# A change to a kernel

A Trainium2 kernel in raw Bass. Each change is traced through the code before it is run; then its result is given, and at the end why.

## The inputs

The reference program's inputs, by name, type and shape:

~~~text
x: float32 [4, 256, 128]
ctx_1024: float32 [4, 64, 128]
mask_BxSxS2_ik0: int32 [4, 256, 64]
mask_SxS2_fk0: float32 [256, 64]
L0_xattn_W_kv: float32 [128, 256]
L0_xattn_b_kv: float32 [256]
L0_xattn_W_q: float32 [128, 128]
L0_xattn_b_q: float32 [128]
L0_xattn_W_o: float32 [128, 128]
L0_xattn_b_o: float32 [128]
L0_ffn_centroids: float32 [16, 128]
L0_ffn_expert_biases: float32 [16]
L0_ffn_Wr: float32 [16, 128, 128]
L0_ffn_br: float32 [16, 128]
L0_ffn_Ws: float32 [2, 128, 128]
L0_ffn_bs: float32 [2, 128]
L1_xattn_ln_gamma: float32 [128]
L1_xattn_ln_beta: float32 [128]
L1_xattn_w_q: float32 [128, 1024]
L1_xattn_w_kv: float32 [128, 2048]
L1_xattn_w_out: float32 [1024, 128]
L1_xattn_b_out: float32 [128]
L1_xattn_gate: float32 [1]
L1_ffn_gate_w: float32 [128, 32]
L1_ffn_shared_gate_w: float32 [128, 256]
L1_ffn_shared_up_w: float32 [128, 256]
L1_ffn_shared_down_w: float32 [256, 128]
L1_ffn_routed_gate_w: float32 [32, 128, 256]
L1_ffn_routed_up_w: float32 [32, 128, 256]
L1_ffn_routed_down_w: float32 [32, 256, 128]
L2_xattn_wq: float32 [128, 128]
L2_xattn_bq: float32 [128]
L2_xattn_wk: float32 [128, 128]
L2_xattn_bk: float32 [128]
L2_xattn_wv: float32 [128, 128]
L2_xattn_bv: float32 [128]
L2_xattn_wo: float32 [128, 128]
L2_xattn_bo: float32 [128]
L2_ffn_g1: float32 [128]
L2_ffn_g2: float32 [128]
L2_ffn_Wq: float32 [128, 128]
L2_ffn_Wkc: float32 [32, 128]
L2_ffn_Wvc: float32 [32, 128]
L2_ffn_Wo: float32 [128, 128]
L2_ffn_Wr: float32 [8, 128]
L2_ffn_expert_bias: float32 [8]
L2_ffn_sW1: float32 [128, 128]
L2_ffn_sW2: float32 [128, 128]
L2_ffn_sW3: float32 [128, 128]
L2_ffn_eW1: float32 [8, 128, 128]
L2_ffn_eW2: float32 [8, 128, 128]
L2_ffn_eW3: float32 [8, 128, 128]
L3_xattn_Wq: float32 [128, 128]
L3_xattn_Wkv: float32 [256, 128]
L3_xattn_Wout: float32 [128, 128]
L3_ffn_centroids: float32 [8, 128]
L3_ffn_ln_g: float32 [8, 128]
L3_ffn_ln_b: float32 [8, 128]
L3_ffn_w1: float32 [8, 128, 512]
L3_ffn_b1: float32 [8, 512]
L3_ffn_w2: float32 [8, 512, 128]
L3_ffn_b2: float32 [8, 128]
~~~

## The kernel

This version passes the check below. Parts that the changes do not touch are left out, as marked.

~~~python
from contextlib import ExitStack
import numpy as np
import concourse.bass as bass
from concourse import mybir
F32 = mybir.dt.float32
BF16 = mybir.dt.bfloat16
I32 = mybir.dt.int32
U32 = mybir.dt.uint32
ALU = mybir.AluOpType
ACT = mybir.ActivationFunctionType
X = mybir.AxisListType.X
P = 128
B, S, D = 4, 256, 128
SC = 64
TILES = B * S // P
H = 16
# ... lines 17 to 22 stand in the diff
LN = (1.0, E5)
LN_LN = (1.0 + E5, E5 * E5)
LN_RMS = (1.0 + E6, E6 * E5)
CONSTS = [("ident", 128), ("count_ge", 128), ("ones", 128), ("headmask16", 16), ("headmask4", 4), ("headmask2", 2), ("pairmask", 2),
          ("cosq", 256), ("sinq", 256), ("rot", 128), ("expdesc", 32), ("token_at", 8), ("tile_end", 7),
          ("expert_at", 32), ("step_at", 40), ("neghalf", 8)]
PATTERNS = [("i64rep", 512), ("neghead16", 1024), ("neghead4", 1024), ("neghead8", 512)]
L0A = [("a0wk", 128), ("a0wv", 128), ("a0wq", 128), ("a0wo", 128), ("a0bv", 128), ("a0bo", 128),
       ("a0bk", 1), ("a0bq", 1)]
# ... lines 32 to 48 left out
    return sum(n for _, n in group)
class Signal:
    def __init__(self, handle):
        self.handle, self.done = handle, 0
class Program:
    def __init__(self, nc, ctx, dram):
        self.nc, self.ctx, self.dram, self.signals = nc, ctx, dram, {}
# ... lines 56 to 63 left out
        for name, group in GROUPS:
# ... lines 65 to 73 left out
            at = 0
# ... lines 75 to 82 left out
        self.ctxT = sb("ctxT", 512)
        self.small = sb("small", 2048)
# ... lines 85 to 92 left out
        self.ps = ctx.enter_context(nc.psum_tensor("ps", [P, 8, BANK], F32))
# ... lines 94 to 96 left out
    def sig(self, name):
        if name not in self.signals:
            self.signals[name] = Signal(self.ctx.enter_context(self.nc.semaphore(name)))
        return self.signals[name]
    def tiles(self, t):
        return t[:, 0:1024].rearrange("p (t d) -> p t d", d=P)
def start_loads(k):
    with k.nc.Block() as block:
        @block.sync
        def _(sp):
            order = dict(k.loads)
            sp.dma_start(order["consts"], k.dram["consts"]).then_inc(k.load_sem["consts"], 16)
            sp.dma_start(order["patterns"], k.dram["patterns"]).then_inc(k.load_sem["patterns"], 16)
            sp.dma_start(k.x[:, :], k.dram["x"]).then_inc(k.load_sem["x"], 16)
            sp.dma_start(k.ctxn[:, :], k.dram["ctx"]).then_inc(k.load_sem["ctx"], 16)
            sp.dma_start(order["l0a"], k.dram["l0a"]).then_inc(k.load_sem["l0a"], 16)
            sp.dma_start(k.maskT0[0:SC, :], k.dram["mask0"]).then_inc(k.load_sem["mask"], 16)
            for half in range(2):
                sp.dma_start(k.maskT3[half * SC:(half + 1) * SC, :], k.dram["mask3"]).then_inc(k.load_sem["mask"], 16)
            for name in ("l0f", "l1a", "l1s"):
                sp.dma_start(order[name], k.dram[name]).then_inc(k.load_sem[name], 16)
            sp.dma_start(k.wmoe[:, 0:EARLY], k.dram["moe1"][:, 0:EARLY]).then_inc(k.load_sem["moe1"], 16)
def constants(k):
    c = k.c
    cast, split, turned = k.sig("cast"), k.sig("split"), k.sig("turned")
    with k.nc.Block() as block:
        @block.vector
        def _(dve):
# ... lines 125 to 133 left out
            rest = k.small[:, 0:256]
# ... lines 135 to 138 left out
            dve.tensor_tensor(rest, k.maskT3, k.mb3[:, 256:512], ALU.subtract).then_inc(split.handle, 1)
# ... lines 140 to 145 left out
        def _(pe):
            pe.wait_ge(k.load_sem["consts"], 16)
            pe.wait_ge(k.load_sem["ctx"], 16)
            for i in range(2):
                pe.transpose(k.ps[:, 0, i * P:(i + 1) * P], k.ctxn[:, i * P:(i + 1) * P],
                             c["ident"]).then_inc(turned.handle, 1)
        @block.scalar
        def _(act):
            act.wait_ge(turned.handle, turned.done + 2)
            v = k.ctxT[:, :].rearrange("p (b two s) -> p b two s", b=B, two=2)
            for i in range(2):
                act.activation(v[:, :, i, :], k.ps[:, 0, 0:256].rearrange("p (b s) -> p b s", b=B), ACT.Copy)
    split.done += 3
    turned.done += 2
def norm_turn(k, outs, turned_src=0, scale=None, bias=None, eps=1e-5, turn_it=True):
# ... lines 161 to 168 left out
    order = [turned_src] + [o for o in range(n) if o != turned_src]
    src = k.tiles(outs[turned_src][0])
    with k.nc.Block() as block:
# ... lines 172 to 196 left out
        def _(pool):
            pool.wait_ge(var.handle, var.done + n)
            half = k.c["neghalf"][:, 0:1].to_broadcast([P, 8 * n])
            pool.tensor_tensor(k.small[:, 96:96 + 8 * n], k.small[:, 64:64 + 8 * n], half, ALU.pow).then_inc(rstd.handle, 1)
        if turn_it:
            @block.tensor
            def _(pe):
                for t in range(TILES):
                    pe.wait_ge(normed.handle, normed.done + t + 1)
                    pe.transpose(k.ps[:, t // 4, (t % 4) * P:(t % 4 + 1) * P], src[:, t, :],
                                 k.c["ident"]).then_inc(turned.handle, 1)
            @block.scalar
            def _(act):
                act.wait_ge(turned.handle, turned.done + 4)
                if scale is None:
                    act.activation(k.xnT[:, 0:512], k.ps[:, 0, :], ACT.Copy)
                else:
                    act.activation(k.xnT[:, 0:512], k.ps[:, 0, :], ACT.Identity, scale=scale,
                                   bias=bias if bias is not None else 0.0)
# ... lines 216 to 222 left out
def rms_turn(k, src, gain, eps):
    step, rstd, normed, turned = k.sig("rms_step"), k.sig("ln_rstd"), k.sig("normed"), k.sig("turned")
    ms, ve, rs = k.small[:, 48:56], k.small[:, 64:72], k.small[:, 72:80]
    sq, dst = k.tiles(k.work), k.tiles(k.xn)
    s3 = k.tiles(src)
    with k.nc.Block() as block:
        @block.vector
        def _(dve):
            dve.tensor_tensor(sq, s3, s3, ALU.mult).then_inc(step.handle, 1)
            dve.wait_ge(step.handle, step.done + 1)
            dve.tensor_reduce(ms, sq, X, ALU.add).then_inc(step.handle, 1)
            dve.wait_ge(step.handle, step.done + 2)
            dve.tensor_scalar(ve, ms, 1.0 / D, eps, ALU.mult, ALU.add).then_inc(step.handle, 1)
            dve.wait_ge(rstd.handle, rstd.done + 1)
            for t in range(TILES):
                dve.tensor_scalar(dst[:, t, :], s3[:, t, :], rs[:, t:t + 1], None, ALU.mult).then_inc(normed.handle, 1)
# ... lines 239 to 241 left out
        def _(pool):
            pool.wait_ge(step.handle, step.done + 3)
            pool.tensor_tensor(rs, ve, k.c["neghalf"], ALU.pow).then_inc(rstd.handle, 1)
        @block.tensor
        def _(pe):
            for t in range(TILES):
                pe.wait_ge(normed.handle, normed.done + t + 1)
                pe.transpose(k.ps[:, t // 4, (t % 4) * P:(t % 4 + 1) * P], dst[:, t, :],
                             k.c["ident"]).then_inc(turned.handle, 1)
        @block.scalar
        def _(act):
            act.wait_ge(turned.handle, turned.done + 4)
            act.activation(k.xnT[:, 0:512], k.ps[:, 0, :], ACT.Identity, scale=gain)
# ... lines 255 to 263 left out
        def _(pe):
            for t in range(TILES):
                pe.transpose(k.ps[:, t // 4, (t % 4) * P:(t % 4 + 1) * P], s3[:, t, :],
                             k.c["ident"]).then_inc(turned.handle, 1)
        @block.scalar
        def _(act):
            act.wait_ge(turned.handle, turned.done + 4)
            act.activation(dst[:, 0:512], k.ps[:, 0, :], ACT.Copy)
        @block.vector
        def _(dve):
            dve.wait_ge(turned.handle, turned.done + 8)
            dve.tensor_copy(dst[:, 512:1024], k.ps[:, 1, :])
# ... lines 276 to 279 left out
class Core:
    def __init__(self, k, heads, hd, keys):
        self.heads, self.hd, self.keys = heads, hd, keys
        self.ct = heads * keys // P
        self.groups = heads * hd // P
        self.cols = self.ct * P
        w, at = k.work, 0
# ... lines 287 to 291 left out
        self.stacked = hd == 8
# ... lines 293 to 297 left out
        else:
# ... lines 299 to 301 left out
            self.kblk = take(B * self.cols).rearrange("p (b n) -> p b n", b=B)
        self.probs = take(2 * self.ct * 256).rearrange("p (r j n) -> p r j n", r=2, j=self.ct)
        if keys == SC:
            self.v = take(B * self.ct * 2 * (hd + 1)).rearrange("p (b j c) -> p b j c", b=B, j=self.ct)
        else:
            self.v = take(TILES * (hd + 1)).rearrange("p (t c) -> p t c", t=TILES)
        self.ot = k.small[:, 1024:1024 + 2 * self.groups * P if self.groups == 1 else 2048]
        self.otw = self.groups * P
        free = self.probs.rearrange("p r j n -> p (r j n)")
# ... lines 311 to 321 stand in the diff
        return self.kblk.rearrange("p b (g h s) -> p b g h s", g=self.groups, s=self.keys)
def cut_in_parts(dve, src, parts, rest, cut):
    dve.tensor_copy(parts[:, 0], src).then_inc(cut.handle, 1)
    dve.wait_ge(cut.handle, cut.done + 1)
    dve.tensor_tensor(rest, src, parts[:, 0], ALU.subtract).then_inc(cut.handle, 1)
    dve.wait_ge(cut.handle, cut.done + 2)
# ... lines 328 to 398 stand in the diff
                sin = c["sinq"][:, None, 0:SC].to_broadcast([P, B, SC])
                cos = c["cosq"][:, None, 0:SC].to_broadcast([P, B, SC])
                dve.wait_ge(rot.handle, rot.done + 1)
                dve.tensor_tensor(tmp, k.ps[:, 1, 0:256].rearrange("p (b s) -> p b s", b=B), sin, ALU.mult)
# ... lines 403 to 446 stand in the diff
    g = a.groups
    halves = [[a.raw[:, h * 512:(h + 1) * 512].rearrange("p (b s) -> p b s", s=S) if rope
               else a.qT[:, 2 * h:2 * h + 2, i, :] for h in range(2)] for i in range(g)]
    with k.nc.Block() as block:
        @block.tensor
        def _(pe):
            for i in range(g):
                for h in range(2):
                    pe.matmul(k.ps[:, 2 * i + h, :], wq[:, i * P:(i + 1) * P], k.xnT[:, h * 512:(h + 1) * 512],
                              start=True, stop=True).then_inc(proj.handle, 1)
            if rope:
                for h in range(2):
                    pe.wait_ge(kept.handle, kept.done + h + 1)
                    pe.matmul(k.ps[:, 4 + h, :], c["rot"], a.raw[:, h * 512:(h + 1) * 512],
                              start=True, stop=True).then_inc(rot.handle, 1)
        @block.scalar
        def _(act):
            for i in range(g):
                for h in range(2):
                    act.wait_ge(proj.handle, proj.done + 2 * i + h + 1)
                    act.activation(halves[i][h], k.ps[:, 2 * i + h, :].rearrange("p (b s) -> p b s", s=S), ACT.Identity,
                                   bias=bq if bq is not None else 0.0).then_inc(kept.handle, 1)
        if row is not None:
            @block.gpsimd
            def _(pool):
                add_row(k, pool, k.x, row)
        if rope:
            @block.vector
            def _(dve):
                sin = c["sinq"][:, None, :].to_broadcast([P, 2, S])
                cos = c["cosq"][:, None, :].to_broadcast([P, 2, S])
                tmp = k.small[:, 0:512].rearrange("p (b s) -> p b s", s=S)
                for h in range(2):
                    q = a.qT[:, 2 * h:2 * h + 2, 0, :]
                    r = a.raw[:, h * 512:(h + 1) * 512].rearrange("p (b s) -> p b s", s=S)
                    dve.wait_ge(kept.handle, kept.done + h + 1)
                    dve.tensor_tensor(q, r, cos, ALU.mult)
                    dve.wait_ge(rot.handle, rot.done + h + 1)
                    if h:
                        dve.wait_ge(step.handle, step.done + 2 * h)
                    dve.tensor_tensor(tmp, k.ps[:, 4 + h, :].rearrange("p (b s) -> p b s", s=S), sin,
                                      ALU.mult).then_inc(step.handle, 1)
                    dve.wait_ge(step.handle, step.done + 2 * h + 1)
                    dve.tensor_tensor(q, q, tmp, ALU.add).then_inc(step.handle, 1)
    proj.done += 2 * g
    kept.done += 2 * g
# ... lines 493 to 505 stand in the diff
            for h in range(2):
                pe.matmul(k.ps[:, h, :], wq, k.xnT[:, h * 512:(h + 1) * 512], start=True,
                          stop=True).then_inc(proj.handle, 1)
# ... lines 509 to 515 stand in the diff
                act.wait_ge(proj.handle, proj.done + h + 1)
                act.activation(raw[h], k.ps[:, h, :], ACT.Identity,
                               bias=bq if bq is not None else 0.0).then_inc(kept.handle, 1)
                if not rope:
                    act.activation(parts[h][:, 0], k.ps[:, h, :], ACT.Identity,
                                   bias=bq if bq is not None else 0.0).then_inc(first.handle, 1)
            for h in range(2):
                if rope:
# ... lines 524 to 534 stand in the diff
            cos = c["cosq"][:, None, :].to_broadcast([P, 2, S])
            tmp = k.small[:, 0:512].rearrange("p (b s) -> p b s", s=S)
            for h in range(2):
                if rope:
                    q = raw[h].rearrange("p (b s) -> p b s", s=S)
                    dve.wait_ge(rot.handle, rot.done + h + 1)
# ... lines 541 to 568 stand in the diff
        rot.done += 2
        step.done += 4
def attend(k, a, mask, scale, wo, dst):
# ... lines 572 to 578 stand in the diff
    with nc.Block() as block:
# ... lines 580 to 588 stand in the diff
                for n in range(banks):
                    out = k.ps[:, banks * (t % slots) + n, :]
                    if a.stacked:
                        for m, (by_key, ident) in enumerate(mask):
                            pe.matmul(out, by_key(t // 2, t % 2 * P, P), ident, start=m == 0, stop=False)
                        for j in range(4 * n, 4 * n + 4):
                            ins = pe.matmul(out[:, j % 4 * P:(j % 4 + 1) * P], a.qst[0:STACK, t // 2, j, tok],
                                            a.kst[0:STACK, t // 2, j * P:(j + 1) * P], start=not mask, stop=not mask or j % 4 == 3)
# ... lines 597 to 603 left out
                ins.then_inc(scored.handle, 1)
        @block.vector
        def _(dve):
            for t in range(TILES):
                dve.wait_ge(scored.handle, scored.done + t + 1)
                b0 = banks * (t % slots)
                dve.tensor_reduce(mx3[:, t, :], k.ps[:, b0:b0 + banks, :].rearrange("p b (h s) -> p (b h) s", s=a.keys),
                                  X, ALU.max).then_inc(topped.handle, 1)
# ... lines 612 to 619 stand in the diff
    mT = k.mT[0:3 * heads, :]
    psb = k.ps[:, 0:2, :].rearrange("p b n -> p (b n)").bitcast(BF16)
    with nc.Block() as block:
        @block.vector
        def _(dve):
            dve.tensor_copy(parts[:, :, 0, :], mx3).then_inc(step.handle, 1)
            dve.wait_ge(step.handle, step.done + 1)
            dve.tensor_tensor(rest, mx3, parts[:, :, 0, :], ALU.subtract).then_inc(step.handle, 1)
            dve.wait_ge(step.handle, step.done + 2)
            dve.tensor_copy(parts[:, :, 1, :], rest).then_inc(step.handle, 1)
            dve.wait_ge(step.handle, step.done + 3)
            dve.tensor_tensor(parts[:, :, 2, :], rest, parts[:, :, 1, :], ALU.subtract).then_inc(step.handle, 1)
# ... lines 632 to 634 left out
        def _(pe):
            pe.wait_ge(step.handle, step.done + 4)
            for t in range(TILES):
                pe.transpose(psb[0:3 * heads, t * P:(t + 1) * P], parts[:, t].rearrange("p q h -> p (q h)"),
                             k.identb[:, :]).then_inc(turned.handle, 1)
# ... lines 640 to 653 left out
    with nc.Block() as block:
# ... lines 655 to 705 left out
        def _(dve):
            rec = k.small[:, 256:256 + 2 * heads]
            for t in range(TILES):
# ... lines 709 to 720 left out
                for n_, (pa, pr, po, shape) in enumerate(parts_):
                    dve.reciprocal(pr, pa[:, :, hd:hd + 1]).then_inc(recipd.handle, 1)
# ... lines 723 to 730 left out
    kept, out_made, added = k.sig("ot_kept"), k.sig("wo_made"), k.sig("wo_added")
# ... lines 732 to 753 left out
        def _(act):
            for t in range(TILES):
                act.wait_ge(turned.handle, turned.done + t + 1)
                if t >= 2:
                    act.wait_ge(out_made.handle, out_made.done + t - 1)
                act.activation(a.ot[:, (t % 2) * a.otw:(t % 2 + 1) * a.otw], k.ps[:, t % 2, 0:a.otw],
                               ACT.Copy).then_inc(kept.handle, 1)
        @block.vector
        def _(dve):
            for t in range(TILES):
                dve.wait_ge(out_made.handle, out_made.done + t + 1)
                dve.tensor_tensor(d3[:, t, :], k.ps[:, 2 + t % 2, 0:P], d3[:, t, :], ALU.add).then_inc(added.handle, 1)
# ... lines 766 to 787 left out
        def _(pe):
            for t in range(TILES):
                ins = pe.matmul(k.ps[:, 0, t * e:(t + 1) * e], k.xnT[:, t * P:(t + 1) * P], w, start=True, stop=True)
            ins.then_inc(made.handle, 1)
        @block.scalar
        def _(act):
            act.wait_ge(made.handle, made.done + 1)
            act.activation(dst, k.ps[:, 0, 0:TILES * e], ACT.Copy)
    made.done += 1
def softmax_top2(k, lg, e, bias, hot1, hot2, p1, p2, scratch):
    step, expd = k.sig("gate_step"), k.sig("gate_exp")
    v = lg.rearrange("p (t e) -> p t e", e=e)
    shape = [P, TILES, e]
    tmp, rest = scratch[:, 0:8], scratch[:, 8:8 + TILES * e].rearrange("p (t e) -> p t e", e=e)
# ... lines 802 to 823 left out
        def _(act):
            act.wait_ge(step.handle, n0 + 3)
            act.activation(lg, lg, ACT.Exp).then_inc(expd.handle, 1)
    step.done += 17
    expd.done += 1
def moe_linear(k):
# ... lines 830 to 837 left out
    scratch = w[:, 600:800]
# ... lines 839 to 841 left out
    step, turned, made, done = k.sig("lin_step"), k.sig("turned"), k.sig("lin_made"), k.sig("lin_done")
    n0 = step.done
    kept = k.sig("lin_kept")
# ... lines 845 to 857 left out
        def _(pool):
            pool.tensor_tensor(k.x[:, :], k.x[:, :], k.xn[:, :], ALU.add)
        @block.tensor
        def _(pe):
            pe.wait_ge(step.handle, n0 + 4)
            for t in range(TILES):
                pe.transpose(k.ps[0:18, t // 4, t % 4 * P:(t % 4 + 1) * P], gate[:, t, :], c["ident"]).then_inc(turned.handle, 1)
        @block.scalar
        def _(act):
            act.wait_ge(turned.handle, turned.done + TILES)
            for h in range(2):
                act.activation(gateT[0:18, h * 512:(h + 1) * 512], k.ps[0:18, h, :], ACT.Copy)
# ... lines 870 to 918 left out
    step, expd, made = k.sig("route_step"), k.sig("gate_exp"), k.sig("route_made")
# ... lines 920 to 985 left out
        def _(act):
            act.wait_ge(step.handle, n0 + 5)
            act.activation(score, top, ACT.Exp, scale=-1.0).then_inc(expd.handle, 1)
        @block.tensor
        def _(pe):
            pe.wait_ge(step.handle, n0 + 6)
            pe.matmul(k.ps[:, 1, 0:TILES * e], w["geb"], hotb, start=True, stop=True).then_inc(made.handle, 1)
            pe.matmul(k.ps[:, 2, 0:TILES * e], w["oneb"], hotb, start=True, stop=True).then_inc(made.handle, 1)
# ... lines 994 to 1017 left out
        def _(dve):
            dve.memset(w["one256"], 1.0)
            dve.memset(w["wf"], 0.0)
            dve.tensor_copy(w["geb"], k.c["count_ge"])
            dve.tensor_copy(w["oneb"], k.c["ones"])
    return w
def scatter_rows(k, w, rows, scratch, sorted_rows):
    sent, back = k.sig("rows_scattered"), k.sig("sorted_loaded")
    r3 = k.tiles(rows)
    at = sent.done, back.done
# ... lines 1028 to 1038 left out
def gather_rows(k, w, sorted_rows, scratch, rows):
    sent, back = k.sig("sorted_stored"), k.sig("rows_gathered")
    r3 = k.tiles(rows)
    at = sent.done, back.done
# ... lines 1043 to 1057 left out
def walk_experts(k, w, e, srcT, y, layer):
# ... lines 1059 to 1066 left out
    base = {s: s.done for s in (staged, up, act_done, hid, trn, hT_done, down, acc)}
    at = 4096
# ... lines 1069 to 1072 left out
    tmp = [k.work[:, at + 2816 + i * P:at + 2816 + (i + 1) * P] for i in range(2)]
# ... lines 1074 to 1080 left out
        _, values = nc.values_load_multi_w_load_instructions(
            wi[0:1, bass.ds(i + 40 * row, n)], engines=(kind,), min_val=0, max_val=top,
            skip_runtime_bounds_check_because="routing() clamps the table, whose entries count comparisons")
        return values
    PE, ACTE, DVE = mybir.EngineType.PE, mybir.EngineType.Activation, mybir.EngineType.DVE
    with nc.Block() as block:
# ... lines 1087 to 1126 left out
        def _(act):
            def stage_in(i, r, t, ex, free=True):
# ... lines 1129 to 1132 left out
                else:
                    act.activation(stage[r], s3[:, t, :], ACT.Identity, scale=k.c["f3g"][:, bass.ds(ex, 1)],
                                   bias=k.c["f3b"][:, bass.ds(ex, 1)]).then_inc(staged.handle, 1)
# ... lines 1136 to 1140 left out
            def relu(i, r, ex, free=True):
# ... lines 1142 to 1144 left out
                for f in range(ft):
                    ins = act.activation(ht[r][:, f * P:(f + 1) * P], k.ps[:, 2 + r, f * P:(f + 1) * P], ACT.Relu,
                                         bias=k.c["f3b1"].rearrange("p (e f) -> p e f", f=4)[:, ex, f:f + 1])
# ... lines 1148 to 1167 left out
        def _(dve):
# ... lines 1169 to 1183 left out
            def add_up(i, r, t, m, ex, free=True):
                wait(dve, down, i + 1)
                src = k.ps[:, 4 + r, 0:P]
                if not gated:
                    dve.tensor_tensor(tmp[r], src, k.c["f3b2"].rearrange("p (e n) -> p e n", e=e)[:, ex, :],
                                      ALU.add).then_inc(act_done.handle, 1)
                    wait(dve, act_done, i + 1)
                    src = tmp[r]
                if free:
                    wait(dve, acc, i)
                dve.scalar_tensor_tensor(y3[:, t, :], src, mtab[:, bass.ds(m, 1)], y3[:, t, :],
                                         ALU.mult, ALU.add).then_inc(acc.handle, 1)
# ... lines 1196 to 1218 left out
def swiglu_dense(k, experts, wg, wu, wd, ft, weights, dst, beside=None):
# ... lines 1220 to 1226 left out
    with nc.Block() as block:
# ... lines 1228 to 1255 left out
        def _(act):
            for n in range(len(items) * ft):
                act.wait_ge(made.handle, b[made] + n + 1)
                if n >= 2:
                    act.wait_ge(hid.handle, b[hid] + n - 1)
                act.activation(sg[n % 2], k.ps[:, 2 * (n % 2), :], ACT.Silu).then_inc(silud.handle, 1)
        @block.vector
        def _(dve):
            def hidden(n):
# ... lines 1265 to 1268 left out
                dve.tensor_tensor(h[i % 2][:, f * 512:(f + 1) * 512], k.ps[:, 2 * (n % 2) + 1, :], sg[n % 2],
                                  ALU.mult).then_inc(hid.handle, 1)
            def add_up(m):
                e, half = items[m]
                dve.wait_ge(down.handle, b[down] + m + 1)
                for q in range(4):
# ... lines 1275 to 1277 left out
                    src = k.ps[:, 4 + m % 2, q * P:(q + 1) * P]
                    wt = weights(e, t)
                    if wt is None:
                        dve.tensor_tensor(d3[:, t, :], src, d3[:, t, :], ALU.add).then_inc(acc.handle, 1)
                    else:
                        dve.scalar_tensor_tensor(d3[:, t, :], src, wt, d3[:, t, :], ALU.mult, ALU.add).then_inc(acc.handle, 1)
# ... lines 1284 to 1294 left out
def wait_load(k, names):
    with k.nc.Block() as block:
        @block.sync
        def _(sp):
            for name in names:
                sp.wait_ge(k.load_sem[name], 48 if name == "mask" else 16)
def build(nc, dram):
    with ExitStack() as ctx:
        k = Program(nc, ctx, dram)
        c = k.c
        k.mparts = k.sb("mparts", TILES * 48, BF16)
        k.mT = k.sb("mT", 1024, BF16)
        start_loads(k)
# ... lines 1308 to 1316 stand in the diff
        wait_load(k, ["l0f"])
        moe_linear(k)
        with nc.Block() as block:
            @block.sync
            def _(sp):
                sp.dma_start(k.wmoe[:, EARLY:L1M], dram["moe1"][:, EARLY:L1M]).then_inc(k.load_sem["moe1b"], 16)
# ... lines 1323 to 1325 left out
        with nc.Block() as block:
            @block.scalar
            def _(act):
                act.activation(k.small[:, 100:101], c["a1gate"], ACT.Tanh).then_inc(gate_step.handle, 1)
            @block.vector
            def _(dve):
                dve.wait_ge(gate_step.handle, 1)
                dve.tensor_scalar(c["a1wo"], c["a1wo"], k.small[:, 100:101], None, ALU.mult)
                dve.tensor_scalar(c["a1bo"], c["a1bo"], k.small[:, 100:101], None, ALU.mult)
# ... lines 1335 to 1341 stand in the diff
        wait_load(k, ["l1s"])
        w = route_buffers(k, 32, 7168)
        logits(k, c["f1gw"], 32, w["lg"])
        y, srt, xsT = k.work[:, 0:1024], k.work[:, 1024:2048], k.work[:, 2048:3072]
        xs = k.small[:, 1024:2048]
        routing(k, 32, w, w["score"], None)
        with nc.Block() as block:
            @block.vector
            def _(dve):
                dve.tensor_tensor(k.tiles(xs), k.tiles(k.xn), w["score"][:, :, None].to_broadcast([P, TILES, D]), ALU.mult)
# ... lines 1352 to 1358 left out
        gather = gather_rows(k, w, y, dram["scratch1"], xs)
        with nc.Block() as block:
            @block.sync
            def _(sp):
                for name in ("l2a", "l2f", "l3a"):
                    sp.dma_start(dict(k.loads)[name], dram[name]).then_inc(k.load_sem[name], 16)
# ... lines 1365 to 1377 stand in the diff
        norm_turn(k, [(xl, LN), (k.xn, LN_RMS)], 1, c["f2g1"])
        a = Core(k, 4, 32, S)
        kept, made = k.sig("k_kept"), k.sig("v_proj")
        with nc.Block() as block:
            @block.tensor
            def _(pe):
                for h in range(2):
                    pe.matmul(k.ps[:, h, :], c["f2wkc"], k.xnT[:, h * 512:(h + 1) * 512], start=True,
                              stop=True).then_inc(kept.handle, 1)
# ... lines 1387 to 1391 left out
            def _(dve):
                for b in range(B):
                    dve.wait_ge(kept.handle, kept.done + b // 2 + 1)
                    src = k.ps[:, b // 2, b % 2 * S:(b % 2 + 1) * S]
                    dve.tensor_tensor(a.kblk[:, b, :].rearrange("p (h s) -> p h s", s=S),
                                      src[:, None, :].to_broadcast([P, 4, S]),
                                      c["headmask4"][:, :, None].to_broadcast([P, 4, S]), ALU.mult)
            @block.scalar
            def _(act):
                act.wait_ge(made.handle, made.done + 1)
                act.activation(a.v[:, :, 0:32], k.ps[:, 2, 0:256].rearrange("p (t d) -> p t d", d=32), ACT.Copy)
            @block.gpsimd
            def _(pool):
                pool.memset(a.v[:, :, 32:33], 1.0)
# ... lines 1406 to 1410 left out
        wk = k.work
# ... lines 1412 to 1417 left out
        step, expd = k.sig("gate_step"), k.sig("gate_exp")
        n0 = step.done
        with nc.Block() as block:
            @block.vector
            def _(dve):
                s = step.handle
                dve.tensor_tensor(p2, p2, p1, ALU.subtract).then_inc(s, 1)
                dve.wait_ge(expd.handle, expd.done + 1)
                dve.tensor_scalar(p1, p2, 1.0, None, ALU.add).then_inc(s, 1)
# ... lines 1427 to 1429 left out
                dve.tensor_tensor(p2, p2, p1, ALU.mult).then_inc(s, 1)
                dve.tensor_tensor(hot1, hot1, p1[:, :, None].to_broadcast([P, TILES, 8]), ALU.mult).then_inc(s, 1)
                dve.wait_ge(s, n0 + 5)
                dve.tensor_tensor(hot2, hot2, p2[:, :, None].to_broadcast([P, TILES, 8]), ALU.mult).then_inc(s, 1)
# ... lines 1434 to 1436 left out
            def _(act):
                act.wait_ge(step.handle, n0 + 1)
                act.activation(p2, p2, ACT.Exp).then_inc(expd.handle, 1)
# ... lines 1440 to 1442 left out
                     lambda e, f: c["f2w3"][:, e * P:(e + 1) * P], lambda e, f: c["f2w2"][:, e * P:(e + 1) * P], 1,
                     lambda e, t: comb[:, t, e:e + 1] if e < 8 else None, xl)
        with nc.Block() as block:
            @block.vector
# ... lines 1447 to 1455 stand in the diff
        norm_turn(k, [(k.xn, LN), (xs, LN_LN)])
        w = route_buffers(k, 8, 7168)
        logits(k, c["f3cent"], 8, w["lg"])
        routing(k, 8, w, w["score"], None)
        move_rows(k, scatter_rows(k, w, xs, dram["scratch0"], srt))
# ... lines 1461 to 1464 left out
        step = k.sig("addrow")
        with nc.Block() as block:
            @block.vector
            def _(dve):
                dve.tensor_tensor(k.tiles(xs), k.tiles(xs), w["score"][:, :, None].to_broadcast([P, TILES, D]),
                                  ALU.mult).then_inc(step.handle, 1)
                dve.tensor_tensor(k.x[:, :], k.x[:, :], k.xn[:, :], ALU.add).then_inc(step.handle, 1)
                dve.wait_ge(step.handle, step.done + 2)
                dve.tensor_tensor(k.x[:, :], k.x[:, :], xs, ALU.add)
        step.done += 2
        stored = k.sig("stored")
        with nc.Block() as block:
            @block.sync
            def _(sp):
                sp.dma_start(dram["out"], k.x[:, :]).then_inc(stored.handle, 16)
                sp.wait_ge(stored.handle, 16)
def shape_constants():
# ... lines 1482 to 1491 left out
    for name, heads, n, keys in (("neghead16", 16, 1024, 64), ("neghead4", 4, 1024, 256), ("neghead8", 8, 512, 64)):
# ... lines 1493 to 1497 left out
    rot = np.zeros((P, P))
# ... lines 1499 to 1508 left out
def kernel(**i):
# ... lines 1510 to 1512 left out
    def rows(v):
# ... lines 1514 to 1565 left out
    arrays["x"] = by_tile(i["x"].reshape(B * S, D))
    arrays["ctx"] = by_tile(i["ctx_1024"].reshape(B * SC, D))
    arrays["mask0"] = i["mask_BxSxS2_ik0"].transpose(2, 0, 1).reshape(SC, B * S)
    arrays["mask3"] = i["mask_SxS2_fk0"].T
    arrays = {n: np.ascontiguousarray(a) for n, a in arrays.items()}
    nc = bacc.Bacc("TRN2", target_bir_lowering=False, num_devices=1)
    dram = {n: nc.dram_tensor(n + "_in", a.shape, mybir.dt.from_np(a.dtype), kind="ExternalInput").ap()
# ... lines 1573 to 1578 stand in the diff
    out = r.results[0]["out"]
    return out.reshape(P, TILES, D).transpose(1, 0, 2).reshape(B, S, D)
~~~

## The check

Each version is built for the chip and then run in the instruction-level simulator with its race detector on. The run must end, and the outputs must be finite and agree with the reference within bounds. A version can fail by a data race, a semaphore race, a deadlock, NaN or inf, wrong values, a read of memory that it has not written, or a refusal by the build. The simulator fills memory that was never written with NaN and refuses most reads of bytes that still belong to an earlier tile.

## Change 1, to the kernel above

~~~diff
--- before.py
+++ after.py
@@ -17,6 +17,7 @@
 BANK = 512
 BIG = -1e20
 Q_PARTS, K_PARTS = (0, 0, 1, 0, 2, 1), (0, 1, 0, 2, 0, 1)
+PART_AT = (1, 3, 4)
 PAIR = 16
 STACK = PAIR * len(Q_PARTS)
 E5, E6 = 1e-5, 1e-6
@@ -311,11 +312,10 @@
         self.kT = free[:, 0:self.groups * 256]
         self.raw = free[:, 0:1024]
         if self.stacked:
-            self.rest = free[:, 1024:2048]
-            self.parts = free[:, 2048:3584].bitcast(BF16).rearrange("p (q n) -> p q n", q=3)
-            self.kgot = free[:, 256:1280].bitcast(BF16).rearrange("p (j b s) -> p j b s", j=self.ct, b=B)
-            self.krest = free[:, 1280:1536]
-            self.kparts = free[:, 1536:1920].bitcast(BF16).rearrange("p (q n) -> p q n", q=3)
+            self.krest = free[:, 256:512]
+            self.parts = free[:, 1024:2560].bitcast(BF16).rearrange("p (q n) -> p q n", q=3)
+            self.kgot = free[:, 2560:3584].bitcast(BF16).rearrange("p (b j s) -> p b j s", j=self.ct, b=B)
+            self.kparts = free[:, 3584:3968].bitcast(BF16).rearrange("p (q n) -> p q n", q=3)
     def group(self, j):
         return j if self.groups > 1 else 0
     def kview(self):
@@ -328,71 +328,98 @@
     dve.tensor_copy(parts[:, 1], rest).then_inc(cut.handle, 1)
     dve.wait_ge(cut.handle, cut.done + 3)
     dve.tensor_tensor(parts[:, 2], rest, parts[:, 1], ALU.subtract).then_inc(cut.handle, 1)
-def stack_rows(eng, dst, parts, order, cut, base, at, fetched):
-    for q in range(3):
-        eng.wait_ge(cut, base + at[q])
-        for s in range(len(order)):
-            if order[s] == q:
-                for p in range(H // 2):
-                    eng.dma_start(dst[PAIR * s:PAIR * (s + 1), p],
-                                  parts[PAIR * p:PAIR * (p + 1), q]).then_inc(fetched, 16)
-def project_kv(k, a, wk, bk, rope, wv, bv, beside=None):
+def send_part(eng, parts, q, scratch, sent):
+    eng.dma_start(scratch[q], parts[:, q]).then_inc(sent.handle, 16)
+def fetch_part(eng, dst, order, q, scratch, sent, fetched):
+    eng.wait_ge(sent.handle, sent.done + 16 * (q + 1))
+    for s in range(len(order)):
+        if order[s] == q:
+            eng.dma_start(dst[PAIR * s:PAIR * (s + 1)],
+                          scratch[q].rearrange("(p r) (b n) -> r b p n", r=PAIR, b=B)).then_inc(fetched.handle, 16)
+def project_v(k, a, pe, wv, vproj):
+    ctx4 = k.ctxT[:, :].rearrange("p (b two s) -> p b two s", b=B, two=2)
+    for b in range(B):
+        pe.matmul(k.ps[:, 4 + b, 0:a.heads * a.hd], ctx4[:, b].rearrange("p two s -> p (two s)"), wv, start=True,
+                  stop=True).then_inc(vproj.handle, 1)
+def place_values(k, a, dve, bv, cleared, vproj):
+    hd = a.hd
+    dve.wait_ge(cleared.handle, cleared.done + 1)
+    for par in range(2):
+        rows = slice(64 * par, 64 * par + 64)
+        at = par * (hd + 1)
+        dve.memset(a.v[rows, :, :, at + hd:at + hd + 1], 1.0)
+        for b in range(B):
+            dve.wait_ge(vproj.handle, vproj.done + b + 1)
+            src = k.ps[rows, 4 + b, 0:a.heads * hd].rearrange("p (j two d) -> p j two d", two=2, d=hd)[:, :, par, :]
+            dst = a.v[rows, b, :, at:at + hd]
+            if bv is None:
+                dve.tensor_copy(dst, src)
+            else:
+                row = bv[rows, :].rearrange("p (j two d) -> p j two d", two=2, d=hd)[:, :, par, :]
+                dve.tensor_tensor(dst, src, row, ALU.add)
+def project_kv(k, a, wk, wv):
     c = k.c
-    kproj, kept, rot, step, vproj, cleared, ready = (k.sig(n) for n in (
-        "k_proj", "k_kept", "k_rot", "k_step", "v_proj", "v_cleared", "k_ready"))
+    kproj, kept, vproj, cleared = (k.sig(n) for n in ("k_proj", "k_kept", "v_proj", "v_cleared"))
     ctx4 = k.ctxT[:, :].rearrange("p (b two s) -> p b two s", b=B, two=2)
-    g, hd = a.groups, a.hd
-    n = a.heads * hd
-    hm = c["headmask16"] if g == 1 else c["headmask2"]
-    hg = a.heads // g
-    cut, fetched = k.sig("k_cut"), k.sig("k_fetched")
+    g = a.groups
+    kv = a.kview()
     kt = a.kT.rearrange("p (g b s) -> p g b s", g=g, b=B)
     def spread(eng, b):
-        if a.stacked:
-            eng.tensor_tensor(a.kst[0:STACK, b, :].rearrange("p (j two s) -> p j two s", two=2, s=SC),
-                              a.kgot[0:STACK, :, b, None, :].to_broadcast([STACK, a.ct, 2, SC]),
-                              c["pairmask"][0:STACK, None, :, None].to_broadcast([STACK, a.ct, 2, SC]), ALU.mult)
-            return
-        kv = a.kview()
+        eng.wait_ge(kept.handle, kept.done + g)
         for i in range(g):
-            eng.tensor_tensor(kv[:, b, i], kt[:, i, b, None, :].to_broadcast([P, hg, SC]),
-                              hm[:, :, None].to_broadcast([P, hg, SC]), ALU.mult)
+            eng.tensor_tensor(kv[:, b, i], kt[:, i, b, None, :].to_broadcast([P, 2, SC]),
+                              c["headmask2"][:, :, None].to_broadcast([P, 2, SC]), ALU.mult)
     with k.nc.Block() as block:
         @block.tensor
         def _(pe):
             for i in range(g):
                 pe.matmul(k.ps[:, i, 0:256], wk[:, i * P:(i + 1) * P], ctx4[:, :, 0, :], start=True,
                           stop=True).then_inc(kproj.handle, 1)
-            for b in range(B):
-                pe.matmul(k.ps[:, 4 + b, 0:n], ctx4[:, b].rearrange("p two s -> p (two s)"), wv, start=True,
-                          stop=True).then_inc(vproj.handle, 1)
+            project_v(k, a, pe, wv, vproj)
+        @block.scalar
+        def _(act):
+            for i in range(g):
+                act.wait_ge(kproj.handle, kproj.done + i + 1)
+                act.activation(a.kT[:, i * 256:(i + 1) * 256], k.ps[:, i, 0:256], ACT.Copy).then_inc(kept.handle, 1)
+        @block.gpsimd
+        def _(pool):
+            pool.memset(a.v, 0.0).then_inc(cleared.handle, 1)
+            spread(pool, 3)
+        @block.vector
+        def _(dve):
+            for b in range(B - 1):
+                spread(dve, b)
+            place_values(k, a, dve, None, cleared, vproj)
+    kproj.done += g
+    kept.done += g
+    vproj.done += B
+    cleared.done += 1
+def project_k_stacked(k, a, wk, bk, rope, beside=None):
+    c = k.c
+    kproj, kept, rot, step, ready, cut, sent = (k.sig(n) for n in (
+        "k_proj", "k_kept", "k_rot", "k_step", "k_ready", "k_cut", "k_sent"))
+    ctx4 = k.ctxT[:, :].rearrange("p (b two s) -> p b two s", b=B, two=2)
+    with k.nc.Block() as block:
+        @block.tensor
+        def _(pe):
+            pe.matmul(k.ps[:, 0, 0:256], wk, ctx4[:, :, 0, :], start=True, stop=True).then_inc(kproj.handle, 1)
             if rope:
                 pe.wait_ge(kept.handle, kept.done + 1)
                 pe.matmul(k.ps[:, 1, 0:256], c["rot"], a.kT, start=True, stop=True).then_inc(rot.handle, 1)
         @block.scalar
         def _(act):
-            for i in range(g):
-                act.wait_ge(kproj.handle, kproj.done + i + 1)
-                act.activation(a.kT[:, i * 256:(i + 1) * 256], k.ps[:, i, 0:256], ACT.Identity,
-                               bias=bk if bk is not None else 0.0).then_inc(kept.handle, 1)
-            if a.stacked:
-                stack_rows(act, a.kgot[0:STACK].rearrange("p j b s -> p j (b s)"), a.kparts, K_PARTS, cut.handle,
-                           cut.done, (1, 3, 4), fetched.handle)
-        @block.gpsimd
-        def _(pool):
-            pool.memset(a.v, 0.0).then_inc(cleared.handle, 1)
-            if beside:
-                beside[0](pool)
-            else:
-                if a.stacked:
-                    pool.wait_ge(fetched.handle, fetched.done + 16 * H // 2 * len(K_PARTS))
-                else:
-                    pool.wait_ge(ready.handle, ready.done + 1)
-                spread(pool, 3)
+            act.wait_ge(kproj.handle, kproj.done + 1)
+            act.activation(a.kT, k.ps[:, 0, 0:256], ACT.Identity,
+                           bias=bk if bk is not None else 0.0).then_inc(kept.handle, 1)
+            for q in range(3):
+                act.wait_ge(cut.handle, cut.done + PART_AT[q])
+                send_part(act, a.kparts, q, k.dram["kparts"], sent)
         if beside:
+            block.gpsimd(beside[0])
             block.sync(beside[1])
         @block.vector
         def _(dve):
+            dve.wait_ge(kept.handle, kept.done + 1)
             if rope:
                 tmp = k.small[:, 128:384].rearrange("p (b s) -> p b s", b=B)
                 kr = a.kT.rearrange("p (b s) -> p b s", b=B)
@@ -403,44 +430,15 @@
                 dve.tensor_tensor(kr, kr, cos, ALU.mult).then_inc(step.handle, 1)
                 dve.wait_ge(step.handle, step.done + 1)
                 dve.tensor_tensor(kr, kr, tmp, ALU.add).then_inc(ready.handle, 1)
-            else:
-                dve.wait_ge(kept.handle, kept.done + g)
-                dve.memset(k.small[0:1, 80:81], 0.0).then_inc(ready.handle, 1)
-            dve.wait_ge(ready.handle, ready.done + 1)
-            if a.stacked:
-                cut_in_parts(dve, a.kT, a.kparts, a.krest, cut)
-            else:
-                for b in range(B if beside else B - 1):
-                    spread(dve, b)
-            dve.wait_ge(cleared.handle, cleared.done + 1)
-            for par in range(2):
-                rows = slice(64 * par, 64 * par + 64)
-                at = par * (hd + 1)
-                dve.memset(a.v[rows, :, :, at + hd:at + hd + 1], 1.0)
-                for b in range(B):
-                    dve.wait_ge(vproj.handle, vproj.done + b + 1)
-                    src = k.ps[rows, 4 + b, 0:n].rearrange("p (j two d) -> p j two d", two=2, d=hd)[:, :, par, :]
-                    dst = a.v[rows, b, :, at:at + hd]
-                    if bv is None:
-                        dve.tensor_copy(dst, src)
-                    else:
-                        row = bv[rows, :].rearrange("p (j two d) -> p j two d", two=2, d=hd)[:, :, par, :]
-                        dve.tensor_tensor(dst, src, row, ALU.add)
-            if a.stacked:
-                dve.wait_ge(fetched.handle, fetched.done + 16 * H // 2 * len(K_PARTS))
-                for b in range(B if beside else B - 1):
-                    spread(dve, b)
-    if a.stacked:
-        cut.done += 4
-        fetched.done += 16 * H // 2 * len(K_PARTS)
-    kproj.done += g
-    kept.done += g
-    vproj.done += B
-    cleared.done += 1
-    ready.done += 1
+                dve.wait_ge(ready.handle, ready.done + 1)
+            cut_in_parts(dve, a.kT, a.kparts, a.krest, cut)
+    kproj.done += 1
+    kept.done += 1
+    cut.done += 4
     if rope:
         rot.done += 1
         step.done += 1
+        ready.done += 1
 def project_q(k, a, wq, bq, rope, row=None):
     c = k.c
     proj, kept, rot, step = k.sig("q_proj"), k.sig("q_kept"), k.sig("q_rot"), k.sig("q_step")
@@ -493,13 +491,18 @@
     if rope:
         rot.done += 2
         step.done += 4
-def project_q_stacked(k, a, wq, bq, rope, row=None):
+def project_q_stacked(k, a, wq, bq, rope, wv, bv, row=None):
     c = k.c
     proj, kept, rot, step = k.sig("q_proj"), k.sig("q_kept"), k.sig("q_rot"), k.sig("q_step")
     first, left, second, third = k.sig("q_part0"), k.sig("q_rest"), k.sig("q_part1"), k.sig("q_part2")
+    sent, fetched, k_sent, k_fetched = k.sig("q_sent"), k.sig("q_fetched"), k.sig("k_sent"), k.sig("k_fetched")
+    vproj, cleared = k.sig("v_proj"), k.sig("v_cleared")
     raw = [a.raw[:, h * 512:(h + 1) * 512] for h in range(2)]
-    rest = [a.rest[:, h * 512:(h + 1) * 512] for h in range(2)]
     parts = [a.parts[:, :, h * 512:(h + 1) * 512] for h in range(2)]
+    def spread(eng, b):
+        eng.tensor_tensor(a.kst[0:STACK, b, :].rearrange("p (j two s) -> p j two s", two=2, s=SC),
+                          a.kgot[0:STACK, b, :, None, :].to_broadcast([STACK, a.ct, 2, SC]),
+                          c["pairmask"][0:STACK, None, :, None].to_broadcast([STACK, a.ct, 2, SC]), ALU.mult)
     with k.nc.Block() as block:
         @block.tensor
         def _(pe):
@@ -509,7 +512,8 @@
             if rope:
                 for h in range(2):
                     pe.wait_ge(kept.handle, kept.done + h + 1)
-                    pe.matmul(k.ps[:, 4 + h, :], c["rot"], raw[h], start=True, stop=True).then_inc(rot.handle, 1)
+                    pe.matmul(k.ps[:, 2 + h, :], c["rot"], raw[h], start=True, stop=True).then_inc(rot.handle, 1)
+            project_v(k, a, pe, wv, vproj)
         @block.scalar
         def _(act):
             for h in range(2):
@@ -524,11 +528,14 @@
                     act.wait_ge(step.handle, step.done + 2 * h + 2)
                     act.activation(parts[h][:, 0], raw[h], ACT.Copy).then_inc(first.handle, 1)
                 act.wait_ge(left.handle, left.done + h + 1)
-                act.activation(parts[h][:, 1], rest[h], ACT.Copy).then_inc(second.handle, 1)
-        if row is not None:
-            @block.gpsimd
-            def _(pool):
+                act.activation(parts[h][:, 1], raw[h], ACT.Copy).then_inc(second.handle, 1)
+        @block.gpsimd
+        def _(pool):
+            pool.memset(a.v, 0.0).then_inc(cleared.handle, 1)
+            if row is not None:
                 add_row(k, pool, k.x, row)
+            pool.wait_ge(k_fetched.handle, k_fetched.done + 16 * len(K_PARTS))
+            spread(pool, 3)
         @block.vector
         def _(dve):
             sin = c["sinq"][:, None, :].to_broadcast([P, 2, S])
@@ -541,28 +548,35 @@
                     if h:
                         dve.wait_ge(step.handle, step.done + 2 * h)
                     dve.tensor_tensor(q, q, cos, ALU.mult)
-                    dve.tensor_tensor(tmp, k.ps[:, 4 + h, :].rearrange("p (b s) -> p b s", s=S), sin,
+                    dve.tensor_tensor(tmp, k.ps[:, 2 + h, :].rearrange("p (b s) -> p b s", s=S), sin,
                                       ALU.mult).then_inc(step.handle, 1)
                     dve.wait_ge(step.handle, step.done + 2 * h + 1)
                     dve.tensor_tensor(q, q, tmp, ALU.add).then_inc(step.handle, 1)
             for h in range(2):
                 dve.wait_ge(first.handle, first.done + h + 1)
-                dve.tensor_tensor(rest[h], raw[h], parts[h][:, 0], ALU.subtract).then_inc(left.handle, 1)
+                dve.tensor_tensor(raw[h], raw[h], parts[h][:, 0], ALU.subtract).then_inc(left.handle, 1)
             for h in range(2):
                 dve.wait_ge(second.handle, second.done + h + 1)
-                dve.tensor_tensor(parts[h][:, 2], rest[h], parts[h][:, 1], ALU.subtract).then_inc(third.handle, 1)
+                dve.tensor_tensor(parts[h][:, 2], raw[h], parts[h][:, 1], ALU.subtract).then_inc(third.handle, 1)
+            place_values(k, a, dve, bv, cleared, vproj)
+            dve.wait_ge(k_fetched.handle, k_fetched.done + 16 * len(K_PARTS))
+            for b in range(B - 1):
+                spread(dve, b)
         @block.sync
         def _(sp):
+            for q in range(3):
+                fetch_part(sp, a.kgot, K_PARTS, q, k.dram["kparts"], k_sent, k_fetched)
             for q, there in enumerate((first, second, third)):
-                for h in range(2):
-                    sp.wait_ge(there.handle, there.done + h + 1)
-                    fetched = k.sig(f"q_fetched{h}")
-                    for s in range(len(Q_PARTS)):
-                        if Q_PARTS[s] == q:
-                            for p in range(H // 2):
-                                sp.dma_start(a.qst[PAIR * s:PAIR * (s + 1), 2 * h:2 * h + 2, p, :],
-                                             parts[h][PAIR * p:PAIR * (p + 1), q].rearrange(
-                                                 "r (b n) -> r b n", b=2)).then_inc(fetched.handle, 16)
+                sp.wait_ge(there.handle, there.done + 2)
+                send_part(sp, a.parts, q, k.dram["qparts"], sent)
+                if q:
+                    fetch_part(sp, a.qst, Q_PARTS, q - 1, k.dram["qparts"], sent, fetched)
+            fetch_part(sp, a.qst, Q_PARTS, 2, k.dram["qparts"], sent, fetched)
+    sent.done += 48
+    k_sent.done += 48
+    k_fetched.done += 16 * len(K_PARTS)
+    vproj.done += B
+    cleared.done += 1
     for s in (proj, kept, first, left, second, third):
         s.done += 2
     if rope:
@@ -572,7 +586,7 @@
     nc, c = k.nc, k.c
     ct, cols, heads, hd = a.ct, a.cols, a.heads, a.hd
     banks = cols // BANK
-    scored, topped = k.sig("scored"), k.sig("topped")
+    scored, topped, fetched = k.sig("scored"), k.sig("topped"), k.sig("q_fetched")
     mx = k.small[:, 0:TILES * heads]
     mx3 = mx.rearrange("p (t h) -> p t h", h=heads)
     slots = 4
@@ -580,9 +594,8 @@
         @block.tensor
         def _(pe):
             for t in range(TILES):
-                if a.stacked and t % 4 == 0:
-                    fetched = k.sig(f"q_fetched{t // 4}")
-                    pe.wait_ge(fetched.handle, fetched.done + 16 * H // 2 * len(Q_PARTS))
+                if a.stacked and t == 0:
+                    pe.wait_ge(fetched.handle, fetched.done + 16 * len(Q_PARTS))
                 if t >= slots:
                     pe.wait_ge(topped.handle, topped.done + t - slots + 1)
                 tok = slice(t % 2 * P, (t % 2 + 1) * P)
@@ -612,8 +625,7 @@
     scored.done += TILES
     topped.done += TILES
     if a.stacked:
-        for h in range(2):
-            k.sig(f"q_fetched{h}").done += 16 * H // 2 * len(Q_PARTS)
+        fetched.done += 16 * len(Q_PARTS)
     step, turned = k.sig("max_step"), k.sig("turned")
     rest = k.small[:, 128:128 + TILES * heads].rearrange("p (t h) -> p t h", h=heads)
     parts = k.mparts[:, 0:TILES * 3 * heads].rearrange("p (t q h) -> p t q h", q=3, h=heads)
@@ -1308,9 +1320,9 @@
         wait_load(k, ["consts", "patterns", "x", "ctx", "mask", "l0a"])
         constants(k)
         a = Core(k, H, 8, SC)
-        project_kv(k, a, c["a0wk"], c["a0bk"], False, c["a0wv"], c["a0bv"])
+        project_k_stacked(k, a, c["a0wk"], c["a0bk"], False)
         norm_turn(k, [(k.xn, LN)])
-        project_q_stacked(k, a, c["a0wq"], c["a0bq"], False, c["a0bo"])
+        project_q_stacked(k, a, c["a0wq"], c["a0bq"], False, c["a0wv"], c["a0bv"], c["a0bo"])
         mask0 = [(lambda b, at, n: k.mb[0:SC, b * S + at:b * S + at + n], k.i64big[0:SC, :])]
         attend(k, a, mask0, 8 ** -0.5, c["a0wo"], k.x)
         norm_turn(k, [(k.xn, LN)])
@@ -1335,7 +1347,7 @@
         for half in range(2):
             a = Core(k, 8, 64, SC)
             part = slice(half * 512, half * 512 + 512)
-            project_kv(k, a, c["a1wk"][:, part], None, False, c["a1wv"][:, part], None)
+            project_kv(k, a, c["a1wk"][:, part], c["a1wv"][:, part])
             project_q(k, a, c["a1wq"][:, part], None, False, c["a1bo"] if half == 0 else None)
             attend(k, a, [], 64 ** -0.5, c["a1wo"][:, part], k.x)
         norm_turn(k, [(k.xn, LN)])
@@ -1365,13 +1377,13 @@
                 sp.dma_start(k.wmoe[:, 0:L3M], dram["moe3"]).then_inc(k.load_sem["moe3"], 16)
         a = Core(k, H, 8, SC)
         wait_load(k, ["l2a"])
-        project_kv(k, a, c["a2wk"], c["a2bk"], True, c["a2wv"], c["a2bv"], gather)
+        project_k_stacked(k, a, c["a2wk"], c["a2bk"], True, gather)
         with nc.Block() as block:
             @block.vector
             def _(dve):
                 dve.tensor_tensor(k.x[:, :], k.x[:, :], xs, ALU.add)
         norm_turn(k, [(k.xn, LN)])
-        project_q_stacked(k, a, c["a2wq"], c["a2bq"], True, c["a2bo"])
+        project_q_stacked(k, a, c["a2wq"], c["a2bq"], True, c["a2wv"], c["a2bv"], c["a2bo"])
         attend(k, a, [], 8 ** -0.5, c["a2wo"], k.x)
         wait_load(k, ["l2f", "l3a"])
         xl = k.sb("xl", 1024)
@@ -1447,9 +1459,9 @@
             def _(dve):
                 dve.tensor_tensor(k.x[:, :], k.x[:, :], xl[:, :], ALU.add)
         a = Core(k, H, 8, SC)
-        project_kv(k, a, c["a3wk"], None, False, c["a3wv"], None)
+        project_k_stacked(k, a, c["a3wk"], None, False)
         norm_turn(k, [(k.xn, LN)])
-        project_q_stacked(k, a, c["a3wq"], None, False)
+        project_q_stacked(k, a, c["a3wq"], None, False, c["a3wv"], None)
         mask3 = [(lambda b, at, n: k.mb3[:, at:at + n], k.i64[:, :]),
                  (lambda b, at, n: k.mb3[0:SC, 256 + at:256 + at + n], k.i64[0:SC, :])]
         attend(k, a, mask3, D ** -0.5, c["a3wo"], k.x)
@@ -1573,6 +1585,8 @@
             for n, a in arrays.items()}
     dram["out"] = nc.dram_tensor("out", [P, TILES * D], F32, kind="ExternalOutput").ap()
     dram["scratch0"] = nc.dram_tensor("sorted_in", [B * S, D], F32, kind="Internal").ap()
+    dram["kparts"] = nc.dram_tensor("kparts", [3, P, B * SC], BF16, kind="Internal").ap()
+    dram["qparts"] = nc.dram_tensor("qparts", [3, P, B * S], BF16, kind="Internal").ap()
     dram["scratch1"] = nc.dram_tensor("sorted_out", [B * S, D], F32, kind="Internal").ap()
     build(nc, dram)
     r = run(nc, [{n + "_in": a for n, a in arrays.items()}], core_ids=[0])
~~~

### Trace

1. Hunks in order.
- Constants: adds `PART_AT = (1, 3, 4)`.
- `Core`: `krest` becomes free[256:512], `parts` free[1024:2560], `kgot` free[2560:3584] in b-j-s order, `kparts` free[3584:3968]. `rest` is gone.
- Helpers: `stack_rows` is replaced by `send_part` (SBUF to DRAM, +16) and `fetch_part` (wait, then DRAM to SBUF, +16 each). `project_v` and `place_values` are split out (banks 4 to 7).
- `project_kv` keeps only the unstacked case. `project_k_stacked` is new, with `k_cut` and `k_sent`.
- `project_q_stacked`: the rotation moves to banks 2 and 3, V joins in banks 4 to 7, `rest` is folded into `raw`, and it gains `q_sent`, `q_fetched`, `k_fetched` and the spreads on Pool and VectorE.
- `attend`: one wait on `q_fetched` at t == 0.
- Call sites change, and DRAM tensors `kparts` [3,128,256] and `qparts` [3,128,1024] are added.

2. Sizes. With 16 heads and 64 keys, ct = 1024/128 = 8, so `probs` takes 2*8*256 = 4096 columns. `parts` has 1536 words = 3072 bf16 = 3*1024. `kgot` has 1024 words = 2048 bf16 = 4*8*64. `kparts` has 384 words = 768 bf16 = 3*256. The top is 3968, inside 4096. `raw` 0:1024, `parts`, `kgot` and `kparts` are pairwise disjoint. `kT` 0:256 and `krest` 256:512 lie under `raw`, but both are dead after the cut.

3. Does anything destroy `kparts` before its transfer finishes? It now stays in use beyond the K block. In the Q block the writes inside `free` go to `raw`, `parts` and `kgot`, none at 3584. `attend` writes the probabilities later, and before that VectorE and Pool have waited for `k_fetched` + 96. `norm_turn` stands between; its lines 172 to 196 are left out, as are the start offset of `free` and the table positions that `gather` uses. No finding rests on them.

4. K cut. `cut_in_parts` increments at part 0 (1), rest (2), part 1 (3), part 2 (4). `PART_AT` = 1, 3, 4 matches. The producing VectorE instructions carry the increments, so ScalarE's sends read finished parts. `cut.done += 4` matches. The rope case waits `kept`, `rot`, `step`, then `ready` before the cut, and its counters advance by one each.

5. V. `pool.memset(a.v, 0.0)` gives `cleared` one increment and `place_values` waits for it. Matmul b goes to bank 4+b with its own increment, and VectorE waits for b+1 before reading that bank. When VectorE reads bank 4, PE can be writing 5, 6 or 7. The Q projections use 0 and 1, the rotation 2 and 3. These accesses stay in separate banks.

6. In-place remainder. Is `raw[h]` overwritten while still read? With rope, the rotation matmul has finished by the `rot` wait, and ScalarE's part 0 copy reads `raw[h]` before `first`. VectorE waits for `first` at h+1, then writes `raw[h]` and increments `left`. ScalarE waits for `left`, copies part 1 and increments `second`; VectorE waits for that before part 2. Without rope, part 0 comes from PSUM and `first` follows the raw write on the same ScalarE queue, which is strict FIFO; the completion increment comes after both. The chain is closed.

7. Fetch shapes. `scratch[q].rearrange("(p r) (b n) -> r b p n", r=16, b=4)` is [16,4,8,256] for Q and [16,4,8,64] for K. The destinations `qst[16s:16s+16]` and `kgot[16s:16s+16]` match in shape, and only dim 0 of the SBUF side steps partitions. The last dim is contiguous. The source is written with four dimensions; the Trainium skill does not say whether the builder refuses a DMA of that rank, so no finding is taken from it.

8. Totals. `K_PARTS` has part 0 at slots 0, 2, 4, part 1 at 1, 5, part 2 at 3: 6 fetches, 96. Pool and VectorE both wait for `k_fetched.done + 96`. `Q_PARTS` also gives 6 fetches, 96, awaited by PE in `attend` at t == 0. These are waits for the whole count. A cycle of waits? SP fetches K first, whose sends were issued in the earlier block, then Q. ScalarE's and VectorE's Q chain in step 6 does not wait on SP before the spreads. No cycle appears.

9. The intermediate waits on `k_sent`. ScalarE runs, for q = 0, 1, 2, `act.wait_ge(cut.handle, cut.done + PART_AT[q])` and then `eng.dma_start(scratch[q], parts[:, q]).then_inc(sent.handle, 16)`. Nothing waits for send 0 before send 1 is issued. SP later runs `eng.wait_ge(sent.handle, sent.done + 16 * (q + 1))`.
- First trip: SP waits for 16 and reads `scratch[0]`. Sends 0, 1 and 2 may all be in flight on this semaphore.
- Middle trip: SP waits for 32 and reads `scratch[1]`.
- Last trip: SP waits for 48, which needs every increment.
Can other increments meet 16? Page "DMA: Bandwidth & Descriptors" of the Trainium skill states that completion is not FIFO per issuing engine, and that two in-flight DMAs sharing a semaphore let the later one's engine completions fill the earlier one's count. With some of the 16 from send 1 and the rest from send 0, the wait passes while part of `scratch[0]` is unwritten. Likewise 32 can come from partial counts.

10. Does an intervening block order them? SP's fetch follows the end of the K block and `norm_turn`, but no printed line waits for `k_sent` in between. ScalarE's issue order fixes only when sends start. Elapsed time is not an order, so the suspicion stands.

11. The same pattern on `q_sent`, all inside one block. SP waits for `first` + 2 and sends 0; it waits for `second` + 2 and sends 1; then `fetch_part(..., q - 1, ...)` with q - 1 = 0 waits for `sent.done + 16`. Both sends are outstanding at that wait, so send 1's increments can help to meet it. Next, send 2 is issued after `third`, and fetch 1 waits for 32. Send 0 with partial counts of sends 1 and 2 can supply 32 while send 1 is unfinished. Only the final wait for 48 is unambiguous. The reads of `qparts` for parts 0 and 1 are therefore also unordered against their writes.

12. Contrast with removed waits. The old fetches moved SBUF to SBUF directly and their semaphores were waited at full totals, one semaphore per half of Q. The three `mask` loads likewise share a semaphore whose only printed wait is for 48. Those are sound because every outstanding increment is required; the new 16 and 32 thresholds are not of that kind.

13. Remaining places. Reuse of the DRAM scratch by a later layer follows the full 96 waits on its fetches, so it is ordered. `kst` batches 0 to 2 are written by VectorE and batch 3 by Pool, disjoint. The unstacked `spread` waits for `kept` + g on both engines.

14. Weighing. The ambiguous waits are present in all three stacked layers and first met at `k_sent` 16 in layer 0. The resulting unordered DRAM read has the same cause, but the semaphore wait is the first thing wrong. The unseen buffer positions and the four-dimensional DMA remain lesser risks. The forecast is a semaphore race at the first `fetch_part` waits.

Verdict before the run: it fails with a semaphore race (chance of passing: 19 in 100).

### Result

The version failed with a semaphore race.

~~~text
SemaphoreRace: SP (I-325) waits for semaphore $124 k_sent >= 16, which can be met by Activation (I-152) (incremented it to 16) and also by Activation (I-156) (incremented it to 48): on hardware the wait may pass after either.
~~~

## Trying a fix

Step 9 found it: semaphore $124, SP's wait I-325 for 16, is the part 0 fetch; Activation I-152 is send 0 and I-156, reaching 48, send 2. Each part needs its own semaphore, and step 11's `q_sent` needs the same.

~~~diff
--- before.py
+++ after.py
@@ -330,7 +330,7 @@
     dve.tensor_tensor(parts[:, 2], rest, parts[:, 1], ALU.subtract).then_inc(cut.handle, 1)
 def send_part(eng, parts, q, scratch, sent):
-    eng.dma_start(scratch[q], parts[:, q]).then_inc(sent.handle, 16)
+    eng.dma_start(scratch[q], parts[:, q]).then_inc(sent[q].handle, 16)
 def fetch_part(eng, dst, order, q, scratch, sent, fetched):
-    eng.wait_ge(sent.handle, sent.done + 16 * (q + 1))
+    eng.wait_ge(sent[q].handle, sent[q].done + 16)
     for s in range(len(order)):
         if order[s] == q:
@@ -397,6 +397,7 @@
 def project_k_stacked(k, a, wk, bk, rope, beside=None):
     c = k.c
-    kproj, kept, rot, step, ready, cut, sent = (k.sig(n) for n in (
-        "k_proj", "k_kept", "k_rot", "k_step", "k_ready", "k_cut", "k_sent"))
+    kproj, kept, rot, step, ready, cut = (k.sig(n) for n in (
+        "k_proj", "k_kept", "k_rot", "k_step", "k_ready", "k_cut"))
+    sent = [k.sig(f"k_sent{q}") for q in range(3)]
     ctx4 = k.ctxT[:, :].rearrange("p (b two s) -> p b two s", b=B, two=2)
     with k.nc.Block() as block:
@@ -496,5 +497,6 @@
     proj, kept, rot, step = k.sig("q_proj"), k.sig("q_kept"), k.sig("q_rot"), k.sig("q_step")
     first, left, second, third = k.sig("q_part0"), k.sig("q_rest"), k.sig("q_part1"), k.sig("q_part2")
-    sent, fetched, k_sent, k_fetched = k.sig("q_sent"), k.sig("q_fetched"), k.sig("k_sent"), k.sig("k_fetched")
+    sent, k_sent = ([k.sig(f"{n}_sent{q}") for q in range(3)] for n in "qk")
+    fetched, k_fetched = k.sig("q_fetched"), k.sig("k_fetched")
     vproj, cleared = k.sig("v_proj"), k.sig("v_cleared")
     raw = [a.raw[:, h * 512:(h + 1) * 512] for h in range(2)]
@@ -573,6 +575,6 @@
                     fetch_part(sp, a.qst, Q_PARTS, q - 1, k.dram["qparts"], sent, fetched)
             fetch_part(sp, a.qst, Q_PARTS, 2, k.dram["qparts"], sent, fetched)
-    sent.done += 48
-    k_sent.done += 48
+    for s in sent + k_sent:
+        s.done += 16
     k_fetched.done += 16 * len(K_PARTS)
     vproj.done += B
~~~

Every fetch now waits for the full 16 of the one send that wrote its part, so no other part's completion can meet the wait. Each of the six counters advances by 16 a layer, and a later layer's send follows the earlier wait. Four more semaphores are needed. The left-out buffer positions and a second fault hidden behind this race are the remaining risks. Chance of passing: 82 in 100.

The patched version passed the check.

The pass confirms that one semaphore per part closes the race on the `k_sent` waits, and that no further fault shows in the check. The patch cures the fault: the three sends may still be in flight together, and no part of the change is given up. The `q_sent` half was not tested alone, so the run does not prove that it was needed. The patched version was not run on a chip.

## Why change 1 failed

The deciding rule is in the page "DMA: Bandwidth & Descriptors" of the Trainium skill: completion is not FIFO per issuing engine, and DMAs in flight on one semaphore can fill each other's count. Where the wait counts DMA increments, a later increment is harmless only when it is ordered after the wait, or after the increments that the wait counted; here it is neither.

Before the change the parts went from SBUF to SBUF in one hop, and `fetched` and `q_fetched0` and `q_fetched1` were waited for only at full totals, so no wait stood for one DMA among several.

A chip could be harmed: SP could fetch `scratch[0]` before send 0 has landed, and read stale or unwritten bytes. That harm was not run.

The trace in hindsight. The forecast before the first run was right. Steps 9 and 10 decided it, and both hold: three sends are outstanding on one semaphore, and nothing before SP's first fetch waits for them. Recounted: six fetches make 96, the three sends make 48, and the buffers end at column 3968 of 4096.

The result settles step 10's doubt: nothing in the left-out lines, block ends included, orders the sends to the checker's satisfaction. Step 3's unseen offsets and step 7's four-dimensional DMA are settled for this check by the patched version, which keeps both.

Step 11's second fault, the same pattern on `q_sent`, was never reported on its own, because the check stopped at `k_sent`. The patched version does not have it, since `q_sent` is split in the same way.

To carry over. When a change sends parts by several DMAs on one semaphore and fetches each part after an intermediate count, check whether a later send can be in flight at that wait without having been issued after the counted sends had completed. If so, only the full total is unambiguous: give each send a semaphore of its own, or wait for each send's full count before issuing the next.
